# Hand-off of the V tables through DRAM and the start of the mask phase in the graph-attention kernel

A Trainium2 kernel in raw Bass, reviewed for correctness before it was run.

## The reference

~~~python
import numpy as np
import jax
import jax.numpy as jnp
def _softmax(x, axis=-1):
    return jax.nn.softmax(x, axis=axis)
def _gelu(x):
    return jax.nn.gelu(x, approximate=True)
def _silu(x):
    return jax.nn.silu(x)
def _sigmoid(x):
    return jax.nn.sigmoid(x)
def _layernorm(x, axis=-1, eps=1e-5):
    m = jnp.mean(x, axis=axis, keepdims=True)
    v = jnp.var(x, axis=axis, keepdims=True)
    return (x - m) / jnp.sqrt(v + eps)
def _scatter_add(tgt, idx, src, axis=0):
    return tgt.at[idx].add(src)
def _segment_sum(src, seg, n):
    return jax.ops.segment_sum(src, seg, n)
kernel_name = 'mk_adj_resnorm_d1_adj_256_2992c4'
def setup_inputs(seed: int = 0):
    np.random.seed(seed)
    _w = jnp.asarray
    def _rec_inputs():
        import jax
        import jax.numpy as jnp
        _gk = jax.random.key(seed)
        x = -0.000929 + 1 * jax.random.normal(jax.random.fold_in(_gk, 1), (8192, 256), jnp.float32)
        _a = jax.random.bernoulli(jax.random.fold_in(_gk, 2), 0.000976562, (8192, 8192))
        _a = jnp.logical_or(_a, jnp.swapaxes(_a, -1, -2))
        _a = jnp.logical_or(_a, jnp.eye(8192, dtype=bool))
        adj = _a.astype(jnp.int32)
        return x, adj
    x, adj = _rec_inputs()
    def _L0_gnn_setup():
        import jax, jax.numpy as jnp
        import numpy as np
        N = 4096
        IN_F = 256
        OUT_F = 64
        HEADS = 4
        NEG_SLOPE = 0.2
        key = jax.random.key(seed)
        k1, k2, k3, k4 = jax.random.split(key, 4)
        x = jax.random.normal(k1, (N, IN_F), dtype=jnp.float32)
        W = jax.random.normal(k2, (HEADS, IN_F, OUT_F), dtype=jnp.float32) * (1.0 / np.sqrt(IN_F))
        a = jax.random.normal(k3, (HEADS, 2 * OUT_F), dtype=jnp.float32) * (1.0 / np.sqrt(2 * OUT_F))
        adj_matrix = jax.random.randint(k4, (N, N), 0, 2, dtype=jnp.int32)
        return {'x': x, 'W': W, 'a': a, 'adj_matrix': adj_matrix}
    _L0_gnn_all = _L0_gnn_setup()
    _L0_gnn_in = {k: v for k, v in _L0_gnn_all.items() if k in ('W', 'a', )}
    del _L0_gnn_all
    return {
        "x": x,
        "adj": adj,
        "L0_gnn_W": _L0_gnn_in["W"],
        "L0_gnn_a": _L0_gnn_in["a"],
    }
def reference(x, adj, L0_gnn_W, L0_gnn_a):
    import jax
    import jax.numpy as jnp
    def _L0_gnn_ref(x, W, a, adj_matrix):
        import jax, jax.numpy as jnp
        import numpy as np
        N = 4096
        IN_F = 256
        OUT_F = 64
        HEADS = 4
        NEG_SLOPE = 0.2
        heads, in_f, out_f = W.shape
        n = x.shape[0]
        xt = jnp.einsum('ni,hio->hno', x, W)
        src = jnp.einsum('hnf,hf->hn', xt, a[:, :out_f])
        dst = jnp.einsum('hnf,hf->hn', xt, a[:, out_f:])
        e = jax.nn.leaky_relu(src[:, :, None] + dst[:, None, :], NEG_SLOPE)
        mask = (adj_matrix > 0)[None, :, :]
        e = jnp.where(mask, e, -jnp.inf)
        attention = jax.nn.softmax(e, axis=2)
        h_prime = jnp.einsum('hij,hjf->hif', attention, xt)
        return h_prime.transpose(1, 0, 2).reshape(n, heads * out_f)
    x = _layernorm(x + _L0_gnn_ref(x, L0_gnn_W, L0_gnn_a, adj), axis=-1)
    return x
_drawn_inputs = setup_inputs
def setup_inputs(seed=0):
    import zlib
    import numpy as np
    out = dict(_drawn_inputs(seed))
    spreads = {}
    factors = {}
    for name, (base, spread) in spreads.items():
        noise = np.random.default_rng([zlib.crc32(name.encode()), seed]).standard_normal(out[name].shape)
        drawn = base * np.exp(spread * noise) if base else spread * noise
        out[name] = jnp.asarray(drawn.astype(out[name].dtype))
    for name, factor in factors.items():
        out[name] = (out[name] * factor).astype(out[name].dtype)
    return out
~~~

## The kernel before

This version failed with a data race:

~~~text
RaceCondition: Single-core race (core 0)
WRITE(big) without proper synchronization with prior op READ(big) that updates v_out0 to 144, but this WRITE only waited on v_out0 >= 128. The prior op is SDMA packets on HWDGE queue of SP (qSPDynamicHW) engines 0,1,2,3,4,5,6,7,8,9,10,11,12,13,14,15 (#54 on engine 0).
Prior Instruction I-148 :  SP DMACopy out=[dt.float16@v_parts_set:R[SP_tmp_146][[1040, 128], [2129920, 4], [1, 1040]], R64[SP_bcreg1_lo:SP_bcreg1_hi]] in=[dt.float16@big_set+32768:[[48288, 128], [1040, 4], [1, 1040]], R64[SP_bcreg1_lo:SP_bcreg1_hi]] queue=qSPDynamicHW mode=Copy oob_is_err=True cce_op=AluOpType.bypass single_packet=False ant_dge_precooked=True  update:S[v_out0]+=16
Current Instruction I-2867 : DVE TensorScalarPtr wait:S[pos_done]>=1 out=[dt.uint32@big_set+16384:[[24144, 128], [1, 1024]]] in=[dt.uint32@AT_set:[[16384, 128], [1, 1024]], 1077952576, dt.uint32@big_set+8320:[[24144, 128], [1, 1024]]] op0=AluOpType.bitwise_and reverse0=False op1=AluOpType.bitwise_xor reverse1=False apply_transpose=False is_tensor_scalar_addr=False is_scalar_tensor_tensor=True is_tensor_tensor_scan=False negate_second_output=False  update:S[neg_done]++1
  Fil
~~~

~~~python
import concourse.bass as bass
from concourse import mybir
from contextlib import ExitStack
def gat_residual_norm(nc: bass.Bass, x: bass.AP, adj: bass.AP, W: bass.AP, a: bass.AP, out: bass.AP):
    fp32 = mybir.dt.float32
    fp16 = mybir.dt.float16
    fp8 = mybir.dt.float8e5
    fp8e4 = mybir.dt.float8e4
    u32 = mybir.dt.uint32
    i32 = mybir.dt.int32
    i8 = mybir.dt.int8
    u8 = mybir.dt.uint8
    ALU = mybir.AluOpType
    ACT = mybir.ActivationFunctionType
    AX = mybir.AxisListType
    RMAX = bass.bass_isa.ReduceOp.max
    P = 128
    N, F = x.shape
    H, _, O = W.shape
    B = 4
    T = 8
    CW = B * P
    RW = T * P
    NG = N // CW
    NC = N // RW
    NP = NC * H
    R = N // P
    KF = F // P
    VO = O + 1
    HV = 4 * VO
    SV = B * HV
    WX = F + 2 * H
    NB = 4
    UN = 2 * NG
    HALF = NG // 2
    SLOPE = 0.2
    EPS = 1e-5
    LOW = 2.0 ** 14
    EDGE = (0x40404040, 0x04040404)
    assert N % RW == 0 and F == KF * P and H == 4 and H * O == F and NG % NB == 0
    ctx = ExitStack()
    with ctx:
        def sb(name, shape, dt):
            return ctx.enter_context(nc.sbuf_tensor(name, shape, dt))
        def sem(name):
            return ctx.enter_context(nc.semaphore(name))
        AT = sb("AT", [P, NG, B, 2, P], u32)
        raw = sb("raw", [P, 4, B, CW], i32)
        nat = sb("nat", [P, 2, CW, B], u8)
        d_all = sb("d_all", [P, R, H], fp32)
        ab = sb("ab", [P, R, H, 2], fp32)
        ident = sb("ident", [P, P], fp32)
        mx = sb("mx", [P, H], fp32)
        M = sb("M", [P, H], fp32)
        rden = sb("rden", [P, T], fp32)
        stats = sb("stats", [P, T, 6], fp32)
        mv = sb("mv", [P, T, 2], fp32)
        rstd = sb("rstd", [P, T], fp32)
        half = sb("half", [P, T], fp32)
        big = sb("big", [P, 24144], fp32)
        def words(start, n):
            return big[:, start:start + n]
        Vr = words(0, 8320).bitcast(fp16)
        sgn = words(8320, 4096).bitcast(i8).rearrange("p (n b i) -> p n b i", n=NB, b=B)
        y = words(12416, 2048).rearrange("p (t f) -> p t f", t=T)
        u = words(14464, 1040).rearrange("p (q v) -> p q v", v=VO)
        neg = words(16384, 4096).bitcast(fp8).rearrange("p (n b i) -> p n b i", n=NB, b=B)
        srow = words(20544, 2048).rearrange("p (n i) -> p n i", n=2)
        xt = words(0, R * F).rearrange("p (r h o) -> p r h o", h=H, o=O)
        Vst = [words(16384 + n * 2080, 2080).bitcast(fp16).rearrange("p (h b v) -> p h b v", h=H, b=B) for n in range(2)]
        Wx = words(20544, KF * WX).rearrange("p (k n) -> p k n", k=KF)
        aB = words(21072, H * 2 * O).rearrange("p (h n) -> p h n", h=H)
        prod = words(21584, KF * F).rearrange("p (k h o) -> p k h o", k=KF, h=H)
        sT = words(22096, H * P)[0:R, :].rearrange("r (h p) -> r h p", h=H)
        s_all, dM, tM, tN, tP, e2 = [words(22608 + n * R * H, R * H).rearrange("p (r h) -> p r h", h=H) for n in range(6)]
        e1 = dM
        late = AT[:, HALF:NG].rearrange("p g b s i -> p (g b s i)").bitcast(fp32)
        xg = [late[:, n * B * F:(n + 1) * B * F].rearrange("p (b f) -> p b f", b=B) for n in range(2)]
        xT = [late[:, (2 + n) * B * F:(3 + n) * B * F].rearrange("p (k b q) -> p k b q", k=KF, b=B) for n in range(2)]
        UW = B * H * VO
        U1 = [late[:, n * UW:(n + 1) * UW].rearrange("p (h b v) -> p h b v", b=B, h=H) for n in range(2)]
        U2 = [late[:, (2 + n) * UW:(3 + n) * UW].rearrange("p (h b v) -> p h b v", b=B, h=H) for n in range(2)]
        acc = ctx.enter_context(nc.psum_tensor("acc", [P, 6, 512], fp32))
        tp = ctx.enter_context(nc.psum_tensor("tp", [P, 2, 512], fp32))
        s_dram = nc.dram_tensor("s_rows", [H, N], fp32, kind="Internal").ap()
        v_dram = nc.dram_tensor("v_parts", [H, NG, P, SV], fp16, kind="Internal").ap()
        w_in = sem("w_in")
        a_in = sem("a_in")
        x_in = [sem("x_in0"), sem("x_in1")]
        ident_set = sem("ident_set")
        prod_done = sem("prod_done")
        wx_done = sem("wx_done")
        xTp_done = sem("xTp_done")
        xT_done = sem("xT_done")
        xt_done = sem("xt_done")
        xt_kept = sem("xt_kept")
        mx_done = sem("mx_done")
        M_done = sem("M_done")
        exp_in = sem("exp_in")
        exp_done = sem("exp_done")
        nd_done = sem("nd_done")
        scaled = sem("scaled")
        sTp_done = sem("sTp_done")
        sT_done = sem("sT_done")
        s_out = sem("s_out")
        U1_done = sem("U1_done")
        U2_done = sem("U2_done")
        hi_done = sem("hi_done")
        lo_done = sem("lo_done")
        v_out = [sem("v_out0"), sem("v_out1")]
        v_in = [sem(f"v_in{g}") for g in range(NG)]
        raw_in = [sem(f"raw_in{k}") for k in range(4)]
        conv_done = sem("conv_done")
        tp_done = sem("tp_done")
        at_done = sem("at_done")
        row_in = [sem("row_in0"), sem("row_in1")]
        cmp_done = sem("cmp_done")
        sgn_done = sem("sgn_done")
        pos_done = sem("pos_done")
        neg_done = sem("neg_done")
        sums_done = sem("sums_done")
        part_done = sem("part_done")
        low_done = sem("low_done")
        u_done = sem("u_done")
        wu_done = sem("wu_done")
        join_done = sem("join_done")
        rden_done = sem("rden_done")
        tr_done = sem("tr_done")
        added = sem("added")
        res_in = sem("res_in")
        stats_done = sem("stats_done")
        mv_done = sem("mv_done")
        pow_done = sem("pow_done")
        norm_done = sem("norm_done")
        out_done = sem("out_done")
        pe_passed = sem("pe_passed")
        pool_passed = sem("pool_passed")
        dve_passed = sem("dve_passed")
        block = ctx.enter_context(nc.Block())
        adj_v = adj.rearrange("(c p t) (g w) -> c g p t w", p=P, t=B, w=CW)
        x_v = x.rearrange("(g b p) f -> g p b f", p=P, b=B)
        res_v = x.rearrange("(c t p) f -> c p t f", p=P, t=T)
        out_v = out.rearrange("(c t p) f -> c p t f", p=P, t=T)
        s_v = s_dram.rearrange("h (c w) -> h c w", w=RW)
        sgnu = sgn.bitcast(u8)
        pos = sgn.bitcast(fp8)
        natw = [nat[:, n].rearrange("p w t -> p (w t)").bitcast(fp32) for n in range(2)]
        dflat = d_all[:, :, :].rearrange("p r h -> p (r h)")
        def word(t, n):
            return t[:, n].rearrange("p b i -> p (b i)").bitcast(u32)
        def edges(g):
            return AT[:, g].rearrange("p b s i -> p (b s i)")
        def xt_of(g):
            return xt[:, bass.ds(g * B, B)].rearrange("p b h o -> p h b o")
        def e_row(e, g):
            return e[:, bass.ds(g * B, B), :].rearrange("p b h -> p h b")
        def e_of(e, g):
            return e_row(e, g).unsqueeze(3).broadcast_to([P, H, B, O])
        def V_part(n, part):
            return Vst[n].rearrange("p h b v -> p (h b) v")[:, :, part * VO:(part + 1) * VO]
        def rows_of(U):
            return U.rearrange("p h b v -> p (h b) v")
        def slot(t, cd):
            q = t * 2 + cd
            return q // 3, (q % 3) * 2 * VO
        PIECES = ((0, 6), (6, 12), (12, 15), (15, 16))
        PART_OF_ROWS = (0, 0, 0, 1, 1, 1, 2, 2)
        def acc_piece(piece, part):
            q0, q1 = PIECES[piece]
            n = min(3, q1 - q0)
            v = acc[:, q0 // 3:(q1 + 2) // 3, 0:n * 2 * VO].rearrange("p k (s n) -> p k s n", s=n)
            return v[:, :, :, part * VO:(part + 1) * VO]
        def u_piece(piece):
            q0, q1 = PIECES[piece]
            n = min(3, q1 - q0)
            return u[:, q0:q1, :].rearrange("p (k s) v -> p k s v", s=n)
        def scalar_blocks(g):
            return B - g % 2
        def made_at(first, s):
            if not first:
                return [s // 2] if s % 2 == 0 else []
            if s < NG:
                return [k - UN for k in range(NG, UN) if (k - NG) * 2 // 3 == s]
            return [k for k in range(UN) if k * 3 // 2 == s - NG]
        def kept_at(first, after_first, s):
            if first:
                return [k for z in range(max(0, s - 2), s - 1) for k in made_at(True, z)]
            if s < 3:
                return [k - UN for z in range(s + 4 * NG - (2 if after_first else 3), s + 4 * NG - (1 if after_first else 2))
                        if z < 4 * NG for k in made_at(after_first, z)]
            return made_at(False, s - 3)
        @block.sync
        def _(sp):
            for k in range(KF):
                sp.dma_start(Wx[:, k, 0:F].rearrange("p (h o) -> p h o", h=H),
                             W[:, k * P:(k + 1) * P, :].rearrange("h p o -> p h o")).then_inc(w_in, 16)
            sp.dma_start(aB, a.rearrange("(q h) n -> q h n", q=1).broadcast_to([P, H, 2 * O])).then_inc(a_in, 16)
            def load(c, u):
                sp.wait_ge(conv_done, c * UN + u + 1)
                sp.dma_start(raw[:, u % 4], adj_v[2 * c + u % 2, u // 2]).then_inc(raw_in[u % 4], 16)
            with sp.Fori(0, NG // 4) as i:
                for n in range(4):
                    sp.wait_ge(xTp_done, 4 * i + n + 1)
                    sp.dma_start(xg[n % 2], x_v[4 * i + n]).then_inc(x_in[n % 2], 16)
                    sp.wait_ge(conv_done, 4 * i + n + 1)
                    sp.dma_start(raw[:, n], adj_v[n % 2, 2 * i + n // 2]).then_inc(raw_in[n], 16)
            for k in range(NG, NG + 4):
                load(0, k)
            def load_rows(c, h):
                sp.dma_start(srow[:, h % 2, :], s_v[h, c].partition_broadcast(P)).then_inc(row_in[h % 2], 16)
            def load_V(h, g):
                sp.dma_start(Vr[:, g * SV:(g + 1) * SV], v_dram[h, g]).then_inc(v_in[g], 16)
            sp.wait_ge(s_out, 16)
            load_rows(0, 0)
            with sp.Fori(0, HALF) as i:
                for n in range(2):
                    sp.wait_ge(lo_done, 2 * i + n + 3)
                    sp.dma_start(v_dram[:, 2 * i + n].rearrange("h p v -> p h v"),
                                 Vst[n].rearrange("p h b v -> p h (b v)")).then_inc(v_out[n], 16)
            sp.wait_ge(lo_done, NG + 2)
            sp.wait_ge(U2_done, 2 * NG)
            sp.wait_ge(hi_done, 2 * NG)
            for g in range(NG):
                sp.wait_ge(v_out[g % 2], 16 * (g // 2 + 1))
                load_V(0, g)
            def chunk(c, first=False, more=2):
                for h in range(H):
                    for g in range(NG):
                        s = h * NG + g
                        z = s - 2
                        if not (first and z < 0) and not (more == 0 and h == H - 1 and g >= 2):
                            sp.wait_ge(sums_done, 4 * NG * c + z + 5)
                            load_V((z // NG + 1) % H, z % NG)
                        if g == 3 and h < H - 1:
                            load_rows(c, h + 1)
                        if g == 3 and h == H - 1 and more:
                            load_rows(c + 1, 0)
                        for k in made_at(first, s):
                            ahead = (k + 4) // UN + 1
                            if ahead <= more:
                                load(c + ahead, (k + 4) % UN)
            chunk(0, first=True)
            with sp.Fori(1, NC - 2) as c:
                chunk(c)
            chunk(NC - 2, more=1)
            chunk(NC - 1, more=0)
        @block.gpsimd
        def _(pool):
            nc.gpsimd.memset(ident[:, :], 0.0).then_inc(ident_set, 1)
            pool.wait_ge(ident_set, 1)
            nc.gpsimd.affine_select(out=ident[:, :], in_=ident[:, :], compare_op=ALU.not_equal, fill=1.0,
                                    base=0, pattern=[[-1, P]], channel_multiplier=1).then_inc(ident_set, 1)
            nc.gpsimd.memset(half[:, :], -0.5).then_inc(ident_set, 1)
            pool.wait_ge(mx_done, 1)
            nc.gpsimd.partition_all_reduce(M[:, :], mx[:, :], P, RMAX).then_inc(M_done, 1)
            with pool.Fori(0, NG // 2) as i:
                for n in range(2):
                    g = 2 * i + n
                    pool.wait_ge(scaled, 2)
                    pool.wait_ge(lo_done, g + 1)
                    nc.gpsimd.tensor_tensor(out=U2[n][:, :, :, 0:O], in0=xt_of(g), in1=e_of(e2, g),
                                            op=ALU.mult).then_inc(U2_done, 1)
                    nc.gpsimd.tensor_copy(U2[n][:, :, :, O], e_row(e2, g)).then_inc(U2_done, 1)
            def compares(n, g, h):
                pool.wait_ge(sums_done, n + 1)
                pool.sem_inc(pool_passed, 1)
                for b in range(scalar_blocks(g), B):
                    r = (g * B + b) * H + h
                    ins = nc.gpsimd.tensor_scalar(sgnu[:, n_of(g), b, :], srow[:, h % 2, :], dflat[:, r:r + 1], 255.0,
                                                  ALU.is_gt, ALU.mult)
                ins.then_inc(cmp_done, 1)
            def n_of(g):
                return g % NB
            def load_res(c):
                pool.dma_start(y[:, :, :], res_v[c]).then_inc(res_in, 16)
            def deviation(c):
                pool.wait_ge(mv_done, c + 1)
                pool.sem_inc(pool_passed, 1)
                nc.gpsimd.tensor_scalar(rstd[:, :], mv[:, :, 1], EPS, None, ALU.add).then_inc(pow_done, 1)
                pool.wait_ge(pow_done, 2 * c + 1)
                nc.gpsimd.tensor_tensor(out=rstd[:, :], in0=rstd[:, :], in1=half[:, :], op=ALU.pow).then_inc(pow_done, 1)
            def store(c):
                pool.wait_ge(norm_done, T * c + T)
                pool.dma_start(out_v[c], y[:, :, :]).then_inc(out_done, 16)
            pool.wait_ge(lo_done, NG + 2)
            pool.wait_ge(U2_done, 2 * NG)
            load_res(0)
            def chunk(c, first=False):
                for h in range(H):
                    pool.wait_ge(row_in[h % 2], 32 * c + 16 * (h // 2 + 1))
                    for g in range(NG):
                        if scalar_blocks(g) < B:
                            compares((c * H + h) * NG + g, g, h)
                        if not first and h == 0 and g == 11:
                            deviation(c - 1)
                        if not first and h == 0 and g == 15:
                            store(c - 1)
                        if not first and h == 1 and g == 1:
                            pool.wait_ge(out_done, 16 * c)
                            load_res(c)
            chunk(0, first=True)
            with pool.Fori(1, NC) as c:
                chunk(c)
            deviation(NC - 1)
            store(NC - 1)
            pool.wait_ge(out_done, 16 * NC)
        @block.scalar
        def _(act):
            with act.Fori(0, NG // 2) as i:
                for n in range(2):
                    g = 2 * i + n
                    act.wait_ge(xTp_done, g + 3)
                    act.wait_ge(xt_done, g + 1)
                    nc.scalar.activation(xT[n].rearrange("p k b q -> p (k b q)"),
                                         acc[:, 0:2, :].rearrange("p k n -> p (k n)"), ACT.Copy).then_inc(xT_done, 1)
            act.wait_ge(sTp_done, 1)
            act.wait_ge(wx_done, 2)
            nc.scalar.activation(sT.rearrange("r h p -> r (h p)"), acc[0:R, 0, 0:H * P], ACT.Copy).then_inc(sT_done, 1)
            act.wait_ge(sT_done, 1)
            act.dma_start(s_dram.rearrange("h (r p) -> r h p", p=P), sT).then_inc(s_out, 16)
            act.wait_ge(exp_in, 4)
            nc.scalar.activation(e2, dM, ACT.Exp, scale=SLOPE).then_inc(exp_done, 1)
            act.wait_ge(exp_done, 1)
            nc.scalar.activation(e1, dM, ACT.Exp).then_inc(exp_done, 1)
            nc.scalar.activation(ab[:, :, :, 0], tN, ACT.Exp).then_inc(exp_done, 1)
            nc.scalar.activation(ab[:, :, :, 1], tP, ACT.Exp).then_inc(exp_done, 1)
            act.sem_inc(v_out[0], 16)
            act.sem_inc(v_out[1], 16)
            with act.Fori(0, NG // 2) as i:
                for n in range(2):
                    g = 2 * i + n
                    act.wait_ge(U1_done, 2 * g + 2)
                    act.wait_ge(U2_done, 2 * g + 2)
                    act.wait_ge(v_out[n], 16 * i + 16)
                    nc.scalar.activation(V_part(n, 0), rows_of(U1[n]), ACT.Copy, scale=1.0 / LOW).then_inc(hi_done, 1)
                    nc.scalar.activation(V_part(n, 2), rows_of(U2[n]), ACT.Copy, scale=1.0 / LOW).then_inc(hi_done, 1)
            def signs(n, g, h):
                act.wait_ge(sums_done, n + 1)
                for b in range(scalar_blocks(g)):
                    r = (g * B + b) * H + h
                    ins = nc.scalar.activation(sgn[:, g % NB, b, :], srow[:, h % 2, :], ACT.Sign,
                                               bias=dflat[:, r:r + 1], scale=-1.0)
                ins.then_inc(sgn_done, 1)
            def low(p, part):
                if part < 2:
                    act.wait_ge(part_done, 2 * p + part + 1)
                else:
                    act.wait_ge(sums_done, (p + 1) * NG + 4)
                if part == 0:
                    act.wait_ge(added, p + 1)
                for piece in ((0,), (1,), (2, 3))[part]:
                    ins = nc.scalar.activation(u_piece(piece), acc_piece(piece, 1), ACT.Copy, scale=1.0 / LOW)
                ins.then_inc(low_done, 1)
            def chunk(c, first=False):
                for h in range(H):
                    p = c * H + h
                    act.wait_ge(row_in[h % 2], 32 * c + 16 * (h // 2 + 1))
                    for g in range(NG):
                        signs(p * NG + g, g, h)
                        if g == 1 and not (first and h == 0):
                            for part in range(3):
                                low(p - 1, part)
            act.wait_ge(nd_done, 1)
            act.wait_ge(lo_done, NG + 2)
            act.wait_ge(U2_done, 2 * NG)
            chunk(0, first=True)
            with act.Fori(1, NC) as c:
                chunk(c)
            for part in range(3):
                low(NP - 1, part)
        @block.vector
        def _(dve):
            dve.sem_inc(xTp_done, 2)
            dve.sem_inc(xt_done, 2)
            dve.sem_inc(conv_done, 4)
            dve.sem_inc(sums_done, 4)
            dve.sem_inc(neg_done, 4)
            dve.sem_inc(u_done, 3)
            dve.sem_inc(added, 1)
            dve.sem_inc(lo_done, 2)
            dve.sem_inc(xt_kept, 1)
            dve.sem_inc(at_done, 2)
            dve.sem_inc(tp_done, 2)
            dve.sem_inc(xT_done, 1)
            dve.wait_ge(w_in, 16 * KF)
            dve.wait_ge(a_in, 16)
            wv = Wx[:, :, 0:F].rearrange("p k (h o) -> p k h o", h=H)
            for n in range(2):
                for k in range(KF):
                    if n and k == 0:
                        dve.wait_ge(wx_done, 1)
                    nc.vector.tensor_tensor(out=prod[:, k], in0=wv[:, k], in1=aB[:, :, n * O:(n + 1) * O],
                                            op=ALU.mult).then_inc(prod_done, 1)
                dve.wait_ge(prod_done, KF * (n + 1))
                nc.vector.tensor_reduce(Wx[:, :, F + n * H:F + (n + 1) * H], prod, AX.X, ALU.add).then_inc(wx_done, 1)
            def leave(g):
                dve.wait_ge(xt_done, g + 3)
                nc.vector.tensor_copy(xt[:, bass.ds(g * B, B)].rearrange("p b h o -> p b (h o)"), acc[:, 2:2 + B, 0:F])
                nc.vector.tensor_copy(s_all[:, bass.ds(g * B, B), :], acc[:, 2:2 + B, F:F + H])
                nc.vector.tensor_copy(d_all[:, bass.ds(g * B, B), :], acc[:, 2:2 + B, F + H:WX]).then_inc(xt_kept, 1)
            def convert(k, u, plane):
                dve.wait_ge(raw_in[u % 4], 16 * (k // 4) + 16 if isinstance(k, int) else 4 * (k - u % 4) + 16)
                dve.wait_ge(tp_done, k + 1)
                dve.sem_inc(dve_passed, 1)
                to = nat[:, u % 2].rearrange("p (z w) t -> p z t w", z=2)
                of = raw[:, u % 4].rearrange("p t (z w) -> p z t w", z=2)
                if plane == 0:
                    nc.vector.tensor_scalar(to.bitcast(fp8e4), of, 0.0, 1.0, ALU.is_gt, ALU.add, saturate=False).then_inc(conv_done, 1)
                else:
                    nc.vector.tensor_scalar(to, of, 0.0, 59.0, ALU.is_gt, ALU.add).then_inc(conv_done, 1)
            def keep(k, u, plane, fresh=False):
                dve.wait_ge(tp_done, k + 3)
                to = AT[:, u // 2, :, u % 2, :]
                of = tp[:, u % 2, :].bitcast(u32).rearrange("p (b i) -> p b i", b=B)
                if fresh:
                    nc.vector.tensor_scalar(to, of, EDGE[0], None, ALU.bitwise_and).then_inc(at_done, 1)
                else:
                    nc.vector.scalar_tensor_tensor(out=to, in0=to, scalar=EDGE[1 - plane], in1=of,
                                                   op0=ALU.bitwise_and, op1=ALU.bitwise_or).then_inc(at_done, 1)
            for g in range(NG):
                convert(g, g, 0)
                leave(g)
                if g:
                    keep(g - 1, g - 1, 0, fresh=True)
            dve.wait_ge(xt_kept, NG + 1)
            nc.vector.tensor_reduce(mx[:, :], d_all[:, :, :].rearrange("p r h -> p h r"), AX.X, ALU.max).then_inc(mx_done, 1)
            keep(NG - 1, NG - 1, 0, fresh=True)
            dve.wait_ge(M_done, 1)
            Mb = M[:, :].unsqueeze(1).broadcast_to([P, R, H])
            nc.vector.tensor_tensor(out=dM, in0=d_all[:, :, :], in1=Mb, op=ALU.subtract).then_inc(exp_in, 1)
            nc.vector.tensor_tensor(out=tM, in0=s_all, in1=Mb, op=ALU.add).then_inc(exp_in, 1)
            dve.wait_ge(exp_in, 2)
            nc.vector.tensor_scalar(dflat, dflat, -1.0, None, ALU.mult).then_inc(nd_done, 1)
            nc.vector.tensor_scalar(tN, tM, 1.0 - SLOPE, 0.0, ALU.mult, ALU.min).then_inc(exp_in, 1)
            nc.vector.tensor_scalar(tP, tM, SLOPE - 1.0, 0.0, ALU.mult, ALU.min).then_inc(exp_in, 1)
            dve.wait_ge(exp_done, 4)
            nc.vector.tensor_scalar(e1, e1, LOW, None, ALU.mult).then_inc(scaled, 1)
            nc.vector.tensor_scalar(e2, e2, LOW, None, ALU.mult).then_inc(scaled, 1)
            dve.wait_ge(scaled, 2)
            def table1(g, n):
                nc.vector.tensor_tensor(out=U1[n][:, :, :, 0:O], in0=xt_of(g), in1=e_of(e1, g), op=ALU.mult).then_inc(U1_done, 1)
                nc.vector.tensor_copy(U1[n][:, :, :, O], e_row(e1, g)).then_inc(U1_done, 1)
            def lows(g, n):
                dve.wait_ge(hi_done, 2 * g + 2)
                nc.vector.scalar_tensor_tensor(out=V_part(n, 1), in0=V_part(n, 0), scalar=-LOW, in1=rows_of(U1[n]),
                                               op0=ALU.mult, op1=ALU.add)
                nc.vector.scalar_tensor_tensor(out=V_part(n, 3), in0=V_part(n, 2), scalar=-LOW, in1=rows_of(U2[n]),
                                               op0=ALU.mult, op1=ALU.add).then_inc(lo_done, 1)
            table1(0, 0)
            with dve.Fori(0, HALF - 1) as i:
                table1(2 * i + 1, 1)
                lows(2 * i, 0)
                dve.wait_ge(lo_done, 2 * i + 3)
                table1(2 * i + 2, 0)
                lows(2 * i + 1, 1)
                dve.wait_ge(lo_done, 2 * i + 4)
            table1(NG - 1, 1)
            lows(NG - 2, 0)
            lows(NG - 1, 1)
            dve.wait_ge(lo_done, NG + 2)
            def masks_of(n, g, plane, cmps, kept):
                dve.wait_ge(at_done, kept)
                dve.wait_ge(cmp_done, cmps)
                dve.wait_ge(sgn_done, n + 1)
                nc.vector.scalar_tensor_tensor(out=word(sgn, g % NB), in0=word(sgn, g % NB), scalar=EDGE[plane], in1=edges(g),
                                               op0=ALU.bitwise_and, op1=ALU.bitwise_and).then_inc(pos_done, 1)
            def rest_of(n, g, plane):
                dve.wait_ge(sums_done, n + 1)
                dve.wait_ge(pos_done, n + 1)
                nc.vector.scalar_tensor_tensor(out=word(neg, g % NB), in0=edges(g), scalar=EDGE[plane], in1=word(sgn, g % NB),
                                               op0=ALU.bitwise_and, op1=ALU.bitwise_xor).then_inc(neg_done, 1)
            def high(p, part):
                dve.wait_ge(low_done, 3 * p + part + 1)
                for piece in ((0,), (1,), (2, 3))[part]:
                    ins = nc.vector.tensor_tensor(out=u_piece(piece), in0=u_piece(piece), in1=acc_piece(piece, 0), op=ALU.add)
                ins.then_inc(u_done, 1)
            def weigh(p, ec, eh):
                dve.wait_ge(u_done, 3 * p + 6)
                w = ab[:, bass.ds(ec * T, T), eh, :]
                u4 = u.rearrange("p (t c) v -> p t c v", c=2)
                nc.vector.tensor_tensor(out=u4, in0=u4, in1=w.unsqueeze(3).broadcast_to([P, T, 2, VO]),
                                        op=ALU.mult).then_inc(wu_done, 1)
            def join(p):
                dve.wait_ge(wu_done, p + 1)
                u4 = u.rearrange("p (t c) v -> p t c v", c=2)
                nc.vector.tensor_tensor(out=u4[:, :, 0], in0=u4[:, :, 0], in1=u4[:, :, 1], op=ALU.add).then_inc(join_done, 1)
            def inverse(p):
                dve.wait_ge(join_done, p + 1)
                nc.vector.reciprocal(rden[:, :], u.rearrange("p (t c) v -> p t c v", c=2)[:, :, 0, O]).then_inc(rden_done, 1)
            def divide(p):
                dve.wait_ge(rden_done, p + 1)
                u4 = u.rearrange("p (t c) v -> p t c v", c=2)
                nc.vector.tensor_tensor(out=u4[:, :, 1, 0:O], in0=u4[:, :, 0, 0:O],
                                        in1=rden[:, :].unsqueeze(2).broadcast_to([P, T, O]), op=ALU.mult).then_inc(tr_done, 1)
            def add_on(p, ec, eh):
                dve.wait_ge(res_in, 16 * ec + 16)
                dve.wait_ge(tr_done, p + 1)
                u4 = u.rearrange("p (t c) v -> p t c v", c=2)
                yh = y[:, :, eh * O:(eh + 1) * O]
                nc.vector.tensor_tensor(out=yh, in0=yh, in1=u4[:, :, 1, 0:O], op=ALU.add).then_inc(added, 1)
            def moments(c, ts):
                dve.wait_ge(added, 4 * c + 5)
                for t in ts:
                    nc.vector.bn_stats(stats[:, t, :], y[:, t, :]).then_inc(stats_done, 1)
            def spread(c):
                dve.wait_ge(stats_done, T * c + T)
                dve.sem_inc(dve_passed, 1)
                for t in range(T):
                    ins = nc.vector.bn_aggr(mv[:, t, :], stats[:, t, :])
                ins.then_inc(mv_done, 1)
            def normalise(c, ts):
                dve.wait_ge(pow_done, 2 * c + 2)
                for t in ts:
                    nc.vector.tensor_scalar(y[:, t, :], y[:, t, :], mv[:, t, 0:1], rstd[:, t:t + 1],
                                            ALU.subtract, ALU.mult).then_inc(norm_done, 1)
            def chunk(c, plane, first=False, after_first=False, more=True):
                kept = NG + 2 if first else UN * (c + 1) + 2 - sum(
                    len(kept_at(False, after_first, z)) for z in range(3))
                for h in range(H):
                    for g in range(NG):
                        s = h * NG + g
                        n = c * H * NG + s
                        p = c * H + h - 1
                        ec, eh = (c - 1, H - 1) if h == 0 else (c, h - 1)
                        ended = not (first and h == 0)
                        for k in kept_at(first, after_first, s):
                            if k < 0:
                                keep(UN * (c + 1) + k, k + UN, plane, fresh=first)
                                kept = kept + 1
                            elif more:
                                keep(UN * (c + 1) + k, k, 1 - plane)
                                kept = kept + 1
                        masks_of(n, g, plane, c * (NP // NC) * HALF + h * HALF + (g + 1) // 2 + 0, kept)
                        if ended and g == 1:
                            high(p, 0)
                        for k in made_at(first, s):
                            if k < 0:
                                convert(UN * (c + 1) + k, k + UN, plane)
                            elif more:
                                convert(UN * (c + 1) + k, k, 1 - plane)
                        rest_of(n, g, plane)
                        if ended:
                            if g == 1:
                                high(p, 1)
                                high(p, 2)
                            if g == 2:
                                weigh(p, ec, eh)
                            if g == 3:
                                join(p)
                            if g == 4:
                                inverse(p)
                            if g == 5:
                                divide(p)
                            if g == 6:
                                add_on(p, ec, eh)
                        if h == 0 and not first:
                            if g == 8:
                                moments(c - 1, range(0, 4))
                            if g == 9:
                                moments(c - 1, range(4, T))
                            if g == 10:
                                spread(c - 1)
                            if g == 13:
                                normalise(c - 1, range(0, 4))
                            if g == 14:
                                normalise(c - 1, range(4, T))
            chunk(0, 0, first=True)
            chunk(1, 1, after_first=True)
            with dve.Fori(1, NC // 2 - 1) as i:
                chunk(2 * i, 0)
                chunk(2 * i + 1, 1)
            chunk(NC - 2, 0)
            chunk(NC - 1, 1, more=False)
            for part in range(3):
                high(NP - 1, part)
            weigh(NP - 1, NC - 1, H - 1)
            join(NP - 1)
            inverse(NP - 1)
            divide(NP - 1)
            add_on(NP - 1, NC - 1, H - 1)
            moments(NC - 1, range(T))
            spread(NC - 1)
            normalise(NC - 1, range(T))
        @block.tensor
        def _(pe):
            pe.wait_ge(ident_set, 3)
            def turn_x(g, n, i):
                pe.wait_ge(x_in[n], 16 * i + 16)
                pe.wait_ge(xT_done, g + 1)
                for k in range(KF):
                    for b in range(B):
                        ins = nc.tensor.transpose(acc[:, k, b * P:(b + 1) * P], xg[n][:, b, k * P:(k + 1) * P], ident[:, :])
                ins.then_inc(xTp_done, 1)
            def project(g, n):
                pe.wait_ge(xT_done, g + 2)
                pe.wait_ge(xt_kept, g + 1)
                for b in range(B):
                    for k in range(KF):
                        ins = nc.tensor.matmul(acc[:, 2 + b, 0:WX], xT[n][:, k, b, :], Wx[:, k, :],
                                               start=(k == 0), stop=(k == KF - 1))
                ins.then_inc(xt_done, 1)
            def turn_masks(k, u):
                pe.wait_ge(conv_done, k + 5)
                pe.wait_ge(at_done, k + 1)
                for b in range(B):
                    ins = nc.tensor.transpose(tp[:, u % 2, b * P:(b + 1) * P], natw[u % 2][:, b * P:(b + 1) * P], ident[:, :])
                ins.then_inc(tp_done, 1)
            turn_x(0, 0, 0)
            pe.wait_ge(wx_done, 2)
            with pe.Fori(0, NG // 2 - 1) as i:
                turn_x(2 * i + 1, 1, i)
                project(2 * i, 0)
                turn_masks(2 * i, 0)
                turn_x(2 * i + 2, 0, i + 1)
                project(2 * i + 1, 1)
                turn_masks(2 * i + 1, 1)
            turn_x(NG - 1, 1, NG // 2 - 1)
            project(NG - 2, 0)
            turn_masks(NG - 2, 0)
            project(NG - 1, 1)
            turn_masks(NG - 1, 1)
            pe.wait_ge(xt_kept, NG + 1)
            for h in range(H):
                ins = nc.tensor.transpose(acc[0:R, 0, h * P:(h + 1) * P], s_all[:, :, h], ident[:, :])
            ins.then_inc(sTp_done, 1)
            pe.wait_ge(sT_done, 1)
            def sums(p, g):
                pe.wait_ge(neg_done, p * NG + g + 5)
                pe.wait_ge(v_in[g], 16 * p + 16)
                pe.sem_inc(pe_passed, 1)
                opened = set()
                def add(b, cd, t):
                    m = (pos, neg)[cd]
                    k, o = slot(t, cd)
                    opens = g == 0 and k not in opened
                    opened.add(k)
                    v = g * SV + b * HV + cd * 2 * VO
                    return nc.tensor.matmul(acc[:, k, o:o + 2 * VO], m[:, g % NB, b, t * P:(t + 1) * P], Vr[:, v:v + 2 * VO],
                                            start=opens, stop=False, skip_group_check=True)
                if g in (0, NG - 1):
                    for t in range(T):
                        if g == 0 and t in (0, 3, 6):
                            pe.wait_ge(u_done, 3 * p + PART_OF_ROWS[t] + 1)
                            pe.sem_inc(pe_passed, 1)
                        for b in range(B):
                            for cd in range(2):
                                ins = add(b, cd, t)
                        if g == NG - 1 and t in (2, 5):
                            ins.then_inc(part_done, 1)
                else:
                    for b in range(B):
                        for cd in range(2):
                            for t in range(T):
                                ins = add(b, cd, t)
                ins.then_inc(sums_done, 1)
            def one_pass(p, units):
                for g in range(NG):
                    for k, u in units(g):
                        turn_masks(k, u)
                    sums(p, g)
            for h in range(H):
                one_pass(h, lambda g, h=h: [(UN + k, k % UN) for k in made_at(True, h * NG + g)])
            with pe.Fori(H, NP - H) as p:
                one_pass(p, lambda g: [((p + H) * HALF + g // 2, g // 2)] if g % 2 == 0 else [])
            with pe.Fori(NP - H, NP) as p:
                one_pass(p, lambda g: [])
_INS = ['x', 'adj', 'L0_gnn_W', 'L0_gnn_a']
_OUTS = [((8192, 256), 'float32')]
def kernel(**inputs):
    import numpy as _np
    import concourse.bacc as _bacc
    from concourse import mybir as _mybir
    from concourse.bass_utils import run_bass_kernel_spmd as _run
    nc = _bacc.Bacc("TRN2", target_bir_lowering=False, num_devices=1)
    arrays, args = {}, []
    for name in _INS:
        a = _np.ascontiguousarray(inputs[name])
        arrays[f"in_{name}_dram"] = a
        args.append(nc.dram_tensor(f"in_{name}_dram", a.shape, _mybir.dt.from_np(a.dtype), kind="ExternalInput").ap())
    for i, (shape, dtype) in enumerate(_OUTS):
        dt = _mybir.dt.from_np(_np.dtype(dtype))
        args.append(nc.dram_tensor(f"out_{i}_dram", shape, dt, kind="ExternalOutput").ap())
    gat_residual_norm(nc, *args)
    r = _run(nc, [arrays], core_ids=[0])
    return r.results[0]["out_0_dram"]
~~~

## The change

The preamble builds fp16 high and low V tables in two staging buffers, `Vst`, and writes them to `v_parts`. It then reloads them per head into `Vr`, while the words of `Vst` are used again for the `neg` masks. The change makes the reload waits count the credit of 16 that ScalarE puts on each `v_out` semaphore. It also makes VectorE wait for the last staging store on both semaphores before it starts writing masks.

~~~diff
--- before.py
+++ after.py
@@ -220,9 +220,9 @@
             sp.wait_ge(lo_done, NG + 2)
             sp.wait_ge(U2_done, 2 * NG)
             sp.wait_ge(hi_done, 2 * NG)
             for g in range(NG):
-                sp.wait_ge(v_out[g % 2], 16 * (g // 2 + 1))
+                sp.wait_ge(v_out[g % 2], 16 * (g // 2 + 2))
                 load_V(0, g)
             def chunk(c, first=False, more=2):
                 for h in range(H):
                     for g in range(NG):
@@ -457,8 +457,10 @@
             table1(NG - 1, 1)
             lows(NG - 2, 0)
             lows(NG - 1, 1)
             dve.wait_ge(lo_done, NG + 2)
+            for n in range(2):
+                dve.wait_ge(v_out[n], 16 * (HALF + 1))
             def masks_of(n, g, plane, cmps, kept):
                 dve.wait_ge(at_done, kept)
                 dve.wait_ge(cmp_done, cmps)
                 dve.wait_ge(sgn_done, n + 1)
~~~

## The check

The check is the build for the chip, then a run in the instruction-level simulator with its race detector on. The run must end, and the outputs must be finite and agree with the reference within bounds. The ways it can end:

A. it passes
B. a data race: two accesses to the same memory (SBUF, PSUM or DRAM) that nothing orders, a PSUM bank conflict among them
C. a semaphore race: a wait that different increments can meet, or an increment or clear that is not ordered with a wait and can change what the wait sees
D. deadlock or hang: instructions wait on each other for ever, whether the build finds the cycle, the simulator stops, or the run times out
E. NaN or inf turns up in an output or on the way
F. wrong values: finite, but they differ from the reference by more than the check allows
G. a read of memory that was never written or still holds another tile's data, or an access out of bounds
H. the build refuses the kernel: no space, an operand or instruction that the hardware rules do not allow, or a check of the builder such as low-precision accumulation
I. the chip stops the program with an error

## The review, before the run

**`v_out` counts.** ScalarE adds 16 to each semaphore, then SP issues 8 stores on each, so the final value is 16 + 8·16 = 144. The store of group g brings `v_out[g % 2]` to 16·(g//2 + 2), which is now the wait before `load_V(0, g)`: 32 for g = 0 and 144 for g = 14 and 15. VectorE waits for `16 * (HALF + 1)` = 144 on both. Only one store per semaphore is in flight, because ScalarE waits `16 * i + 16` before it refills a buffer and SP waits `lo_done`.

**`Vst` against `neg`.** `Vst` covers words 16384–20544 and `neg` covers 16384–20480. The only writer of `neg` is `rest_of`, which now follows both 144 waits. The stores need `lo_done` up to 18, which VectorE has already posted, so the new waits cannot block. `srow` starts at 20544, just past `Vst[1]`.

**`xt` reused as `Vr`, `sgn`, `y`, `u`.** SP, Pool, ScalarE and VectorE all wait for `lo_done` at NG + 2. SP, Pool and ScalarE also wait for `U2_done`, and VectorE inherits it through `hi_done`. Safe.

**`Vr`.** The reload of slot z%16 waits for `sums_done` at 64c + z + 5, so the sums that read the slot have finished. TensorE waits `16 * p + 16`. In the last chunk the reloads stop at z = 47, which is the last one needed.

**`srow`.** The load at g = 3 follows sums at g = 1 of the same pass. Those sums need the sign and compare work of that step, so the previous pass has finished with the other buffer. Safe.

**Masks.** `sums_done` starts at 4, so `n + 1` means sums n−4 are done, which matches four buffers. Compares run only at odd g, and (g+1)//2 counts them correctly.

**PSUM.** Parts 0, 1 and 2 are banks 0–1, 2–3 and 4–5. The waits at t = 0, 3, 6 and the `part_done` increments at t = 2, 5 fall on those borders. `start` is set once per bank per pass. `tp` holds the other two banks; each transpose waits for keep k−2.

**Units.** In chunk 0, units 16–31 are made three per two steps. Turn 18 waits for keep 16 at step 2. Convert 20 waits for turn 18, and turn 20 waits for keep 18 at step 3. Each wait points to work that does not depend on the waiter. The `kept` base for chunk 1 is 66 − 1 = 65, equal to 63 keeps plus 2. Raw loads total 256, and the `ahead <= more` test drops those past the end.

**Tail.** `load_res(c)` follows `out_done`, and `add_on` waits for `res_in`. Pool posts its g = 15 compare before it blocks in `store`. No cycle.

**Numerics.** Converted bytes are 0x38/0x40 on plane 0 and 0x3B/0x3C on plane 1, so OR-ing them disturbs neither bit 0x40 nor bit 0x04. Read as e5m2 these weights are 2 and 2^-14, and the scale cancels in the row normalisation. The high and low fp16 parts keep enough precision.

**Least trusted place.** `keep` rewrites half of an `AT` group in place on VectorE and waits only for `tp_done`. Usually the wait of `rest_of` on `pos_done` has already proved that older reads finished. The immediately preceding `rest_of` is not proved finished. In chunk 0, step 39 reads group 7 and step 40 writes its second half (k = 15). In later chunks the pairs are steps 20/21 on group 4 and 42/43 on group 10.

These are write-after-read on one in-order engine. The Trainium skill's VectorE page says the next op does not start until the pipe has emptied, and its warning is about read-after-write. The read-after-write here is covered by `dve.wait_ge(at_done, kept)`. The other plane's bits of the word are preserved, so values are right either way. The remaining doubt is that the preamble does guard such pairs, for example `act.wait_ge(exp_done, 1)`. A detector that demands a semaphore for them would stop here.

Chances: A 0.64, B 0.21, C 0.03, D 0.03, E 0.01, F 0.04, G 0.02, H 0.01, I 0.01.

Forecast: A

## The result

The version failed with a data race.

~~~text
RaceCondition: Single-core race (core 0)
WRITE(AT) without proper synchronization with prior op READ(AT) which is DVE instruction #319, but this WRITE is only synchronized with DVE instructions through #318.
Prior Instruction I-3360 : DVE TensorScalarPtr wait:S[pos_done]>=40 out=[dt.uint32@big_set+19456:[[24144, 128], [1, 1024]]] in=[dt.uint32@AT_set+7168:[[16384, 128], [1, 1024]], 1077952576, dt.uint32@big_set+11392:[[24144, 128], [1, 1024]]] op0=AluOpType.bitwise_and reverse0=False op1=AluOpType.bitwise_xor reverse1=False apply_transpose=False is_tensor_scalar_addr=False is_scalar_tensor_tensor=True is_tensor_tensor_scan=False negate_second_output=False  update:S[neg_done]++1
Current Instruction I-3362 : DVE TensorScalarPtr wait:S[tp_done]>=50 out=[dt.uint32@AT_set+7296:[[16384, 128], [256, 4], [1, 128]]] in=[dt.uint32@AT_set+7296:[[16384, 128], [256, 4], [1, 128]], 1077952576, dt.uint32@tp_set+512:[[1024, 128], [1, 512]]] op0=AluOpType.bitwise_and reverse0=False op1=AluOpType.bitwise_or reverse1=False apply_transpose=False is_tensor_scalar_addr=False is_scalar_tensor_tensor=True is_tensor_tensor_scan=False negate_second_output=False  update:S[at_done]++1
Prior Instruction Traceback:
  File
~~~

## The repair

A later version passed the same check. Against the failing version:

~~~diff
--- before.py
+++ after.py
@@ -408,8 +408,10 @@
                     nc.vector.tensor_scalar(to.bitcast(fp8e4), of, 0.0, 1.0, ALU.is_gt, ALU.add, saturate=False).then_inc(conv_done, 1)
                 else:
                     nc.vector.tensor_scalar(to, of, 0.0, 59.0, ALU.is_gt, ALU.add).then_inc(conv_done, 1)
-            def keep(k, u, plane, fresh=False):
+            def keep(k, u, plane, fresh=False, n=0, g=0):
                 dve.wait_ge(tp_done, k + 3)
+                if not fresh:
+                    dve.wait_ge(neg_done, n - (g - u // 2 - 1) % NG + 4)
                 to = AT[:, u // 2, :, u % 2, :]
                 of = tp[:, u % 2, :].bitcast(u32).rearrange("p (b i) -> p b i", b=B)
                 if fresh:
@@ -527,10 +529,10 @@
                         ended = not (first and h == 0)
                         for k in kept_at(first, after_first, s):
                             if k < 0:
-                                keep(UN * (c + 1) + k, k + UN, plane, fresh=first)
+                                keep(UN * (c + 1) + k, k + UN, plane, first, n, g)
                                 kept = kept + 1
                             elif more:
-                                keep(UN * (c + 1) + k, k, 1 - plane)
+                                keep(UN * (c + 1) + k, k, 1 - plane, False, n, g)
                                 kept = kept + 1
                         masks_of(n, g, plane, c * (NP // NC) * HALF + h * HALF + (g + 1) // 2 + 0, kept)
                         if ended and g == 1:
~~~

## Which parts matter

Each of these was run through the same check:

- only the part of the repair at lines 411 to 413 (from `def keep(k, u, plane, fresh=False):`) of the failing version: was refused by the build ("ValueError: I-3094: sem-ge-imm wait on semaphore #154 (neg_done) compares with -11, which the hardware reads as unsigned 4294967285. A wait value must be between 0 and 2147483647. /   line 688, in kernel: r = _run(nc, [arrays], core_ids=[0])")

## Why

**The fault.** `keep` rewrites half of an `AT` group in place on VectorE. In the failing version its only wait is `dve.wait_ge(tp_done, k + 3)`, which says that the transposed mask is in PSUM. Nothing in `keep` waits for the last `rest_of` that read the same group.

**Reading the message.** The prior instruction waits `pos_done]>=40`. In `rest_of` that is `n + 1`, so n = 39: chunk 0, h = 2, g = 7. It reads `AT_set+7168`, and 7168 = 7·1024 is the start of group 7.

The current instruction waits `tp_done]>=50`, so k + 3 = 50 and the unit is 47 = 32 + 15, with u = 15. It writes `AT_set+7296` = 7·1024 + 128, the second half of group 7. `kept_at(True, …, 40)` looks at z = 38, and 15·3//2 = 22 = 38 − 16. This `keep` therefore runs at the top of step 40, before `masks_of`.

**What was proved by then.**
- The `pos_done` wait in `rest_of(39)` proves the `masks_of` of step 39, which is consistent with the message's "#318".
- The `tp_done` wait leads to the transpose made at step 38. TensorE issues that after the sums of step 37, so it proves `rest_of` only up to step 37.
- No compute instruction of step 39 follows `rest_of(39)` for VectorE to wait on. Its read, "#319", is unproved when `keep` writes.

**Why only some steps.** With a gap of two or more steps between reader and writer, the next step's `rest_of` waits on a later `pos_done`, and that covers the earlier read. A gap of one step has no such cover.

By count, chunk 0's units give gap one at steps 39/40 (group 7). They give it again at 63/64 (group 15, unit 31, kept at the start of chunk 1). The steady chunks give it at 20/21 (group 4) and 42/43 (group 10). The tool stopped at the first; the others were not run on their own.

**The repair.** `dve.wait_ge(neg_done, n - (g - u // 2 - 1) % NG + 4)` names the last reader. `neg_done` starts at 4, so `rest_of` of step m brings it to m + 5. The last reader of group u//2 is step n − 1 − (g − u//2 − 1) % NG, which gives exactly that value.

At step 40, g = 8 and u//2 = 7, so the wait is 44 = 39 + 5. This is a real order on the reader's completion semaphore, not a silencing of the check. Where the gap is larger, the wait was already implied. `fresh` keeps are excluded: they run in the preamble and at the start of chunk 0, before any `rest_of` has read their groups.

**Both parts are needed.** The lines in `keep` alone leave n = 0 and g = 0. For u = 0 the value is 0 − 15 + 4 = −11, and the build refused exactly that number. The two changed call sites supply the real `n` and `g`. The call sites alone were not run.

**The change under review.** The `v_out` waits have nothing to do with this race. The run now gets past the `big` race and stops at one that was already in the code, and both edits remain in the passing version.

## On a chip

Probably only the checker objects: the `keep` of this pair preserves the bits under `EDGE[0]`, the only bits `rest_of` takes from `AT`, and it ORs in bytes 0x3B or 0x3C, which leave bit 0x40 clear, so the read gives the same masks before or after the write. This rests on the code; the Trainium skill's VectorE page measures stale data for same-engine read-after-write, not for write-after-read, and no chip run is shown.

## The review in hindsight

The review found the place and the exact pair: "In chunk 0, step 39 reads group 7 and step 40 writes its second half (k = 15)". It also saw that "The immediately preceding `rest_of` is not proved finished", and then chose A with B at 0.21.

The step that went wrong is the weight put on "These are write-after-read on one in-order engine." The pairs are that, but the forecast took program order on VectorE to be enough for the check. The page it cited also says that a next op which is not held starts earlier, and that the drain is no visibility fence.

The kernel itself points to the answer. Several of its same-engine waits guard nothing but write-after-read:
- `dve.wait_ge(wx_done, 1)` before `prod` is rewritten.
- `dve.wait_ge(lo_done, 2 * i + 3)` before `table1` refills `U1`.
- `act.wait_ge(exp_done, 1)` before `e1` overwrites `dM`.

The review cited the last of these and still treated the question as a remaining doubt. The argument that values are right either way bears on F, not on B.

The list of pairs was also one short. Unit 31 is kept at step 64, just after step 63 has read group 15.

## What to carry to other kernels

For every in-place rewrite, find the last reader of those bytes and the semaphore that proves it complete, even when reader and writer sit on the same engine; this race detector did not take program order on VectorE as an answer. In a skewed schedule, compute the gap between reader and writer for every unit, across chunk borders too, because most gaps may be covered by chance, and here a gap of one step was not. A fix that lets the run pass its first race may only uncover the next one, so review the phase behind it as if it were new. When a wait value is built from arguments, work it out for the defaults: a negative value is refused by the build.
